# A change to a kernel

A Trainium2 kernel in Tile. Each change is traced through the code before it is run; then its result is given, and at the end why.

## The inputs

From the reference program:

~~~python
kernel_name = 'mk_decoder_preln_d2_seqx_r8_4de48b'
~~~

The reference program's inputs, by name, type and shape:

~~~text
x: float32 [64, 64, 256]
ctx_512: float32 [64, 64, 64]
L0_attn_norm_scale: float32 [256]
L0_attn_in_proj_w: float32 [256, 1284]
L0_attn_conv_weight: float32 [4, 512]
L0_attn_conv_bias: float32 [512]
L0_attn_A_log: float32 [4]
L0_attn_dt_bias: float32 [4]
L0_attn_D: float32 [512]
L0_attn_out_proj_w: float32 [512, 256]
L0_xattn_Wq: float32 [2048, 256]
L0_xattn_w_kc_q: float32 [16, 128, 192]
L0_xattn_w_kc_kv: float32 [16, 128, 64]
L0_xattn_W_qr: float32 [16, 192, 64]
L0_xattn_W_kr: float32 [16, 64, 64]
L0_xattn_Wo: float32 [256, 2048]
L0_ffn_Wr: float32 [256, 7]
L0_ffn_br: float32 [7]
L0_ffn_gate_bias: float32 [7]
L0_ffn_Wup: float32 [7, 256, 256]
L0_ffn_bup: float32 [7, 256]
L0_ffn_Wgate: float32 [7, 256, 256]
L0_ffn_bgate: float32 [7, 256]
L0_ffn_Wdown: float32 [7, 256, 256]
L0_ffn_bdown: float32 [7, 256]
L0_ffn_Wsu: float32 [256, 256]
L0_ffn_bsu: float32 [256]
L0_ffn_Wsg: float32 [256, 256]
L0_ffn_bsg: float32 [256]
L0_ffn_Wsd: float32 [256, 256]
L0_ffn_bsd: float32 [256]
L1_attn_time_decay: float32 [256]
L1_attn_time_first: float32 [256]
L1_attn_time_mix_key: float32 [1, 1, 256]
L1_attn_time_mix_value: float32 [1, 1, 256]
L1_attn_time_mix_receptance: float32 [1, 1, 256]
L1_attn_Wk: float32 [256, 256]
L1_attn_Wv: float32 [256, 256]
L1_attn_Wr: float32 [256, 256]
L1_attn_Wo: float32 [256, 256]
L1_ffn_gate_w: float32 [64, 256]
L1_ffn_mask_up_w: float32 [8, 256, 8]
L1_ffn_gate_proj_w: float32 [8, 176, 256]
L1_ffn_up_proj_w: float32 [8, 176, 256]
L1_ffn_down_proj_w: float32 [8, 256, 176]
L1_ffn_inv_map: int32 [8, 8]
~~~

## The kernel

This version passes the check below. Parts that the changes do not touch are left out, as marked.

~~~python
import concourse.bass as bass
import concourse.tile as tile
from concourse import mybir
F32 = mybir.dt.float32
I32 = mybir.dt.int32
AF = mybir.ActivationFunctionType
ALU = mybir.AluOpType
AX = mybir.AxisListType
PSUM = bass.MemoryType.PSUM
P = 128
D = 256
TB = 512
NT = TB // P
S = 64
NB = TB // S
NBLK = 8
STAGES = (0, 1, 2, 3, 4, 5)
# ... lines 18 to 20 left out
NEG = -1e38
def bc(ap, axis, n):
    ap = ap.unsqueeze(axis)
    shape = list(ap.shape)
    shape[axis] = n
    return ap.to_broadcast(shape)
class Net:
    def __init__(self, tc, io):
        self.tc, self.nc, self.io = tc, tc.nc, io
        self.wpools = {}
    def pool(self, name, side, bufs=1):
# ... lines 32 to 34 left out
    def setup(self):
        nc, io = self.nc, self.io
        self.cp = self.tc.alloc_tile_pool(name="const", bufs=1, side="left")
# ... lines 38 to 40 left out
        self.ident = self.cp.tile([P, P], F32, name="ident")
# ... lines 42 to 48 left out
    def mm(self, shape, name):
        return self.pp.tile(shape, F32, tag="mm", bufs=8 - 2 * self.n_big, name=name)
    def big(self, shape, name):
        return self.pp.tile(shape, F32, tag="big", bufs=self.n_big, name=name)
# ... lines 53 to 55 left out
    def stats(self, wk, blk):
        nc = self.nc
        st = wk.tile([P, NT, 6], F32, tag="ln_st", bufs=2, name="ln_st")
        mv = wk.tile([P, NT, 2], F32, tag="ln_mv", bufs=2, name="ln_mv")
# ... lines 60 to 64 left out
        rs = wk.tile([P, NT], F32, tag="ln_rs", bufs=2, name="ln_rs")
        nc.gpsimd.tensor_tensor(rs, ve, self.mhalf, ALU.pow)
        return mv, rs
    def neg_mean_times(self, wk, mv, rs, tag="ln_nm"):
        nm = wk.tile([P, NT], F32, tag=tag, bufs=2, name=tag)
# ... lines 70 to 76 left out
    def transposed(self, h):
        out = []
        for c in range(2):
            ps = self.mm([P, TB], "hT_ps")
# ... lines 81 to 84 left out
    def ln_T(self, wk, blk, eng):
        nc = self.nc
        mv, rs = self.stats(wk, blk)
        nm = self.neg_mean_times(wk, mv, rs)
        h = self.norm(wk, blk, rs, nm, eng)
        ps = self.transposed(h)
        hT = wk.tile([P, 2, TB], F32, tag="hT", bufs=2, name="hT")
        nc.scalar.copy(hT[:, 0], ps[0])
        nc.vector.tensor_copy(hT[:, 1], ps[1])
        return hT
    def add_to_x(self, n, ps):
        self.nc.vector.tensor_add(self.x[:, n], self.x[:, n], ps)
    def w_ssm(self, side):
        nc, io = self.nc, self.io
# ... lines 99 to 105 left out
        w["U"] = wp.tile([P, P], F32, name="ssm_U")
        self.load(w["U"], io["c_U"])
        w["L"] = wp.tile([P, P], F32, name="ssm_L")
# ... lines 109 to 117 left out
        for c in range(2):
            nc.vector.tensor_scalar(w["in"][:, c], w["in"][:, c], w["ns"][:, c:c + 1], None, ALU.mult)
        return w
    def softplus(self, wk, dt, raw):
# ... lines 122 to 126 left out
        nc.vector.scalar_tensor_tensor(ab, raw, -1.0, raw, ALU.mult, ALU.min)
        nc.scalar.activation(e, ab, AF.Exp)
        nc.vector.tensor_scalar(d, e, 2.0, None, ALU.add)
        nc.vector.reciprocal(d, d)
        nc.vector.tensor_mul(s, e, d)
        nc.vector.tensor_mul(z, s, s)
        nc.vector.tensor_scalar(p, z, 1.0 / 17, None, ALU.mult)
        for k in (15, 13, 11, 9, 7, 5, 3):
            nc.vector.scalar_tensor_tensor(p, p, 1.0 / k, z, ALU.add, ALU.mult)
# ... lines 136 to 142 stand in the diff
        r2 = wk.tile([P, NT], F32, tag="r2", bufs=2, name="r2")
        nc.vector.tensor_mul(r2, rs, rs)
        nc.vector.tensor_mul(r2, r2, mv[:, :, 1])
        nc.vector.tensor_scalar(r2, r2, RMS_EPS, None, ALU.add)
        rr = wk.tile([P, NT], F32, tag="rr", bufs=2, name="rr")
        nc.gpsimd.tensor_tensor(rr, r2, self.mhalf, ALU.pow)
        nc.vector.tensor_mul(rr, rr, rs)
        nr = self.neg_mean_times(wk, mv, rr, "ln_nr")
        h = self.norm(wk, blk, rr, nr, nc.gpsimd)
        r1 = wk.tile([P, NT], F32, tag="r1", bufs=2, name="r1")
        nc.vector.tensor_scalar(r1, rs, 1.0, None, ALU.add)
        ps = self.transposed(h)
        hT = wk.tile([P, 2, TB], F32, tag="hT", bufs=2, name="hT")
        nc.scalar.copy(hT[:, 0], ps[0])
        nc.vector.tensor_copy(hT[:, 1], ps[1])
        for t in range(NT):
            n = blk * NT + t
            nc.gpsimd.tensor_scalar(self.x[:, n], self.x[:, n], r1[:, t:t + 1], nm[:, t:t + 1], ALU.mult, ALU.add)
        def proj(col):
            ps = self.mm([P, TB], "proj")
            for c in range(2):
                te.matmul(ps, w["in"][:, c, col:col + P], hT[:, c], start=c == 0, stop=c == 1)
            return ps
        pdt = self.mm([P, NT, 4], "pdt")
        for t in range(NT):
            for c in range(2):
                te.matmul(pdt[:, t], hT[:, c, t * P:(t + 1) * P], w["in"][:, c, 1024:1028], start=c == 0, stop=c == 1)
        raw = wk.tile([P, NT, 4], F32, tag="raw", bufs=2, name="raw")
        nc.vector.tensor_add(raw, pdt, bc(w["dtb"], 1, NT))
        dt = wk.tile([P, NT, 4], F32, tag="dt", bufs=2, name="dt")
        self.softplus(wk, dt, raw)
        la = wk.tile([P, NT, 4], F32, tag="la", bufs=2, name="la")
        nc.vector.tensor_mul(la, dt, bc(w["A"], 1, NT))
        bT = wk.tile([P, TB], F32, tag="bT", bufs=2, name="bT")
# ... lines 177 to 185 stand in the diff
            nc.scalar.activation(acc, px, AF.Identity, bias=w["cb"][:, q:q + 1], scale=w["cw"][:, 3, q:q + 1])
            for k in (2, 1, 0):
                m = 3 - k
                nc.vector.scalar_tensor_tensor(acc[:, :, m:], px[:, :, :S - m], w["cw"][:, k, q:q + 1], acc[:, :, m:], ALU.mult, ALU.add)
            nc.scalar.activation(xs[:, q], acc.rearrange("p b s -> p (b s)"), AF.Silu)
# ... lines 191 to 224 stand in the diff
        w["q"] = wp.tile([P, 2, 16, S], F32, name="xa_q")
        w["vo"] = wp.tile([P, 8, D], F32, name="xa_vo")
        w["cos"] = wp.tile([P, S], F32, name="xa_cos")
        self.load(w["cos"], self.io["c_cos"])
        w["sin"] = wp.tile([P, S], F32, name="xa_sin")
        self.load(w["sin"], self.io["c_sin"])
        return w
    def prep_xattn(self, wk, w, g):
# ... lines 233 to 240 stand in the diff
        for c in range(2):
            self.load(kq[:, c], io["xa_kcqT"][c * 96:(c + 1) * 96, hs])
        qr = get("qr", [S, 4, 192])
        self.load(qr, io["xa_qrT"][:, hs])
        kr = get("kr", [S, 4, S])
        self.load(kr, io["xa_krT"][:, hs])
        kv = get("kv", [P, 4, S])
        self.load(kv, io["L0_xattn_w_kc_kv"].rearrange("h k d -> k h d")[:, hs])
        wo = get("wo", [P, 4, D])
        self.load(wo, io["xa_WoT"].rearrange("(h k) o -> k h o", k=P)[:, hs])
        py = self.mm([96, 2, 4, S], "xp_py")
        for j in range(4):
            for c in range(2):
                te.matmul(py[:, c, j], qr[:, j, c * 96:(c + 1) * 96], kr[:, j], start=True, stop=True)
        y = get("y", [96, 2, 4, S])
        nc.vector.tensor_copy(y, py)
        pz = self.mm([P, 4, S], "xp_pz")
        for j in range(4):
            for c in range(2):
                te.matmul(pz[:, j], kq[:, c, j], y[:, c, j], start=c == 0, stop=c == 1)
        z = get("z", [P, 4, S])
        nc.vector.tensor_copy(z, pz)
        pw = self.mm([P, 2, 4, S], "xp_pw")
        for j in range(4):
            for c in range(2):
                te.matmul(pw[:, c, j], wq[:, j, c * P:(c + 1) * P], z[:, j], start=True, stop=True)
        nc.vector.tensor_copy(w["q"][:, :, hs], pw)
        pv = self.mm([P, 2, D], "xp_pv")
        for j in range(4):
            te.matmul(pv[(j % 2) * S:(j % 2 + 1) * S, j // 2], kv[:, j], wo[:, j], start=True, stop=True)
        nc.vector.tensor_copy(w["vo"][:, 2 * g:2 * g + 2], pv)
    def xattn_kv(self, wk, w, blk):
        nc, te = self.nc, self.nc.tensor
        cv = self.io["ctx_512"].rearrange("b t d -> t b d")[:, blk * NB:(blk + 1) * NB]
        c2 = wk.tile([P, NB, S], F32, tag="c2", bufs=2, name="c2")
        for j in range(2):
            self.load(c2[j * S:(j + 1) * S], cv)
        a = wk.tile([P, NB, S], F32, tag="kva", bufs=1, name="kva")
        b = wk.tile([P, NB, S], F32, tag="kvb", bufs=1, name="kvb")
        nc.gpsimd.tensor_mul(a, c2, bc(w["cos"], 1, NB))
        hf = S // 2
        nc.gpsimd.tensor_mul(b[:, :, :hf], c2[:, :, hf:], bc(w["sin"][:, :hf], 1, NB))
        nc.gpsimd.tensor_mul(b[:, :, hf:], c2[:, :, :hf], bc(w["sin"][:, hf:], 1, NB))
        kv = wk.tile([P, NB, P], F32, tag="kv", bufs=2, name="kv")
        nc.gpsimd.memset(kv, 0.0)
        for j in range(2):
            r = slice(j * S, (j + 1) * S)
            nc.gpsimd.tensor_add(kv[r, :, r], a[r], b[r])
        ps = self.big([P, NB, P], "kvT_ps")
        for i in range(NB):
            te.transpose(ps[:, i], kv[:, i], self.ident)
# ... lines 292 to 338 stand in the diff
        w = dict(pool=wp)
        w["r"] = wp.tile([P, 2, 7], F32, name="moe_r")
        self.load(w["r"], io["L0_ffn_Wr"].rearrange("(c p) e -> p c e", p=P))
        for n, src in (("br", "L0_ffn_br"), ("gb", "L0_ffn_gate_bias"), ("rank", "c_rank")):
# ... lines 343 to 346 left out
        w["bu"], w["bg"] = vec[:, 0:16], vec[:, 16:32]
        w["bd"] = wp.tile([8, D], F32, name="moe_bd")
        self.load(w["bd"][0:7], io["L0_ffn_bdown"])
        self.load(w["bd"][7:8], io["L0_ffn_bsd"].unsqueeze(0))
        for n, a, b in (("u", "L0_ffn_Wup", "L0_ffn_Wsu"), ("g", "L0_ffn_Wgate", "L0_ffn_Wsg"), ("d", "L0_ffn_Wdown", "L0_ffn_Wsd")):
            w[n] = wp.tile([P, 8, 2, D], F32, name="moe_" + n)
# ... lines 353 to 356 left out
    def moe_route(self, wk, w, hT):
        nc, te, v = self.nc, self.nc.tensor, self.nc.vector
# ... lines 359 to 365 left out
        gate, bg, eq, oh, mask, s1 = t("gate"), t("bg"), t("eq"), t("oh"), t("mask"), t("s1", [P, NT])
        v.tensor_add(gate, pl[:, :, 0:7], bc(w["br"], 1, NT))
        v.tensor_add(bg, gate, bc(w["gb"], 1, NT))
        for k in range(2):
# ... lines 370 to 374 left out
            if k == 0:
                v.scalar_tensor_tensor(bg, mask, -3e38, bg, ALU.mult, ALU.add)
        v.tensor_add(mask, mask, oh)
        v.tensor_scalar(mask, mask, BIG, -BIG, ALU.mult, ALU.add)
        v.tensor_add(gate, gate, mask)
        v.tensor_reduce(s1, gate, AX.X, ALU.max)
        v.tensor_sub(gate, gate, bc(s1, 2, 7))
        nc.scalar.activation(gate, gate, AF.Exp)
        v.tensor_reduce(s1, gate, AX.X, ALU.add)
        v.reciprocal(s1, s1)
        pr = t("pr", [P, NT, 8])
        v.memset(pr[:, :, 7], 1.0)
        v.tensor_mul(pr[:, :, 0:7], gate, bc(s1, 2, 7))
        pt = self.mm([8, TB], "prT_ps")
        for i in range(NT):
            te.transpose(pt[:, i * P:(i + 1) * P], pr[:, i], self.ident)
# ... lines 391 to 427 stand in the diff
        w = dict(pool=wp)
        for n in "kvro":
            w[n] = wp.tile([P, 2, D], F32, name="wkv_" + n)
            self.load(w[n], io["L1_attn_W" + n].rearrange("(c p) n -> p c n", p=P))
# ... lines 432 to 434 left out
        nc.scalar.activation(w["td"], w["td"], AF.Exp)
        nc.vector.tensor_scalar(w["td"], w["td"], -1.0, None, ALU.mult)
        w["tdp"] = wp.tile([P, 2, NB, S + 1], F32, name="wkv_tdp")
        nc.vector.memset(w["tdp"], 0.0)
        for c in range(2):
# ... lines 440 to 468 stand in the diff
            return t
        def proj(n, t):
            ps = self.big([P, 2, TB], "p" + n)
            for m in range(2):
# ... lines 473 to 487 stand in the diff
        e1s, e2s, ev = padded("e1s", 0.0), padded("e2s", 0.0), padded("ev", 0.0)
        _, e1 = plain("e1")
        _, e2 = plain("e2")
        for c in range(2):
            q = slice(c * NB, (c + 1) * NB)
            td, tf = w["td"][:, c:c + 1], w["tf"][:, c:c + 1]
            v.scalar_tensor_tensor(e1s[:, q, 1:], mp[:, q], td, mc[:, q], ALU.add, ALU.subtract)
            v.scalar_tensor_tensor(e1[:, q], k[:, q], tf, mp[:, q], ALU.add, ALU.max)
            v.scalar_tensor_tensor(e2[:, q], k[:, q], tf, e1[:, q], ALU.add, ALU.subtract)
        gp.tensor_sub(e1, mp, e1)
        gp.tensor_sub(e2s[:, :, 1:], k, mc)
        for t in (e1s[:, :, 1:], e2s[:, :, 1:], e1, e2):
            nc.scalar.activation(t, t, AF.Exp)
        gp.tensor_mul(ev[:, :, 1:], e2s[:, :, 1:], vs)
        num = wk.tile([P, NQ, S + 1], F32, tag="wk_num", bufs=1, name="wk_num")
        den = wk.tile([P, NQ, S + 1], F32, tag="wk_den", bufs=1, name="wk_den")
        v.tensor_tensor_scan(flat(den), flat(e1s), flat(e2s), 0.0, ALU.mult, ALU.add)
        v.tensor_tensor_scan(flat(num), flat(e1s), flat(ev), 0.0, ALU.mult, ALU.add)
        _, dn = plain("dn")
        o, ov = plain("o", 2)
        v.tensor_mul(dn, e1, den[:, :, :S])
        v.tensor_add(dn, dn, e2)
        v.reciprocal(dn, dn)
        gp.tensor_mul(ov, e1, num[:, :, :S])
        gp.tensor_mul(e2, e2, vs)
# ... lines 513 to 522 stand in the diff
        wp = self.pool("w_gqa", side)
        w = dict(pool=wp)
# ... lines 525 to 543 stand in the diff
        self.load(c1, ctx.rearrange("b t d -> (b t) d").rearrange("(n p) d -> p n d", p=P)[:, blk * NT:(blk + 1) * NT])
# ... lines 545 to 551 stand in the diff
                gp.tensor_copy(vb[r, i, :, j, 0:8], c2[r, i].rearrange("p (q j d) -> p q j d", j=2, d=8)[:, :, j])
        pk = self.mm([S, TB], "pk")
        for t in range(NT):
            te.transpose(pk[:, t * P:(t + 1) * P], c1[:, t], self.ident)
        kT = wk.tile([S, TB], F32, tag="kT", bufs=2, name="kT")
# ... lines 557 to 605 stand in the diff
        w = dict(pool=wp)
        w["r"] = wp.tile([P, 2, S], F32, name="ffn_r")
        self.load(w["r"], io["ffn_rT"].rearrange("(c p) e -> p c e", p=P))
        w["gu"] = wp.tile([P, 8, 2, 352], F32, name="ffn_gu")
        w["d"] = wp.tile([88, 8, 2, D], F32, name="ffn_d")
        for g in range(8):
            self.load(w["gu"][:, g], io["ffn_guT"][g].rearrange("(c p) n -> p c n", p=P))
# ... lines 613 to 615 left out
        w["mgu"] = wp.tile([S, 8, 352], F32, name="ffn_mgu")
        idx = wp.tile([S, S], I32, name="ffn_idx")
        self.load(idx, io["L1_ffn_inv_map"].rearrange("g s -> (g s)").partition_broadcast(S))
        w["at"] = wp.tile([S, S], F32, name="ffn_at")
# ... lines 620 to 623 left out
        v.tensor_copy(w["at"], idx)
        v.tensor_scalar(neg, w["at"], 0.0, float(S), ALU.is_lt, ALU.mult)
        v.tensor_add(w["at"], w["at"], neg)
        v.tensor_scalar(w["at"], w["at"], 0.0, S - 1.0, ALU.max, ALU.min)
        v.tensor_scalar(w["at"], w["at"], row, None, ALU.is_equal)
        return w
    def prep_ffn(self, w):
        for g in range(8):
            ps = self.mm([S, 352], "mgu_ps")
            for c in range(2):
                self.nc.tensor.matmul(ps, w["mu"][:, g, c], w["gu"][:, g, c], start=c == 0, stop=c == 1)
            self.nc.vector.tensor_copy(w["mgu"][:, g], ps)
    def ffn_route(self, wk, w, hT):
        nc, te, v, gp = self.nc, self.nc.tensor, self.nc.vector, self.nc.gpsimd
        def t(n, s, bufs=2):
            return wk.tile(s, F32, tag="fr_" + n, bufs=bufs, name="fr_" + n)
        pl = self.mm([P, NT, S], "pl")
        for i in range(NT):
            for c in range(2):
                te.matmul(pl[:, i], hT[:, c, i * P:(i + 1) * P], w["r"][:, c], start=c == 0, stop=c == 1)
        s1, sc = t("s1", [P, NT]), t("sc", [P, NT, S])
        v.tensor_reduce(s1, pl, AX.X, ALU.max)
        v.tensor_sub(sc, pl, bc(s1, 2, S))
        nc.scalar.activation(sc, sc, AF.Exp)
        v.tensor_reduce(s1, sc, AX.X, ALU.add)
        v.reciprocal(s1, s1)
        v.tensor_mul(sc, sc, bc(s1, 2, S))
        m8, rest = t("m8", [P, NT, 8]), t("rest", [P, NT, S])
        for i in range(NT):
            v.max(m8[:, i], sc[:, i])
            v.match_replace(rest[:, i], m8[:, i], sc[:, i], 0.0)
        v.tensor_sub(sc, sc, rest)
        pt = self.mm([S, TB], "weT_ps")
        for i in range(NT):
            te.transpose(pt[:, i * P:(i + 1) * P], sc[:, i], self.ident)
        weT = t("weT", [S, TB])
        nc.scalar.copy(weT, pt)
        pf = self.mm([P, NT, S], "pf")
        for i in range(NT):
            te.matmul(pf[:, i], weT[:, i * P:(i + 1) * P], w["at"], start=True, stop=True)
        fl, z = t("fl", [P, NT * 8, 8]), t("z", [P, NT * 8, 8])
        v.tensor_copy(fl.rearrange("p (n g) s -> p n (g s)", g=8), pf)
        sca, mx = t("sca", [P, NT * 8]), t("mx", [P, NT * 8])
        v.tensor_reduce(sca, fl, AX.X, ALU.add)
        v.tensor_scalar(z, fl, 0.0, -1e9, ALU.is_equal, ALU.mult)
        v.tensor_add(fl, fl, z)
        v.tensor_reduce(mx, fl, AX.X, ALU.max)
        v.tensor_sub(fl, fl, bc(mx, 2, 8))
        nc.scalar.activation(fl, fl, AF.Exp)
        v.tensor_reduce(mx, fl, AX.X, ALU.add)
        v.reciprocal(mx, mx)
        v.tensor_mul(fl, fl, bc(mx, 2, 8))
        pm = self.mm([S, TB], "smT_ps")
        for i in range(NT):
            te.transpose(pm[:, i * P:(i + 1) * P], fl[:, i * 8:(i + 1) * 8].rearrange("p g s -> p (g s)"), self.ident)
# ... lines 679 to 716 stand in the diff
        for p in range(6):
            if p < 5:
# ... lines 719 to 733 stand in the diff
        self.cp.release()
def host_layout(inputs):
    import numpy as np
    a = {k: np.ascontiguousarray(np.asarray(v)) for k, v in inputs.items()}
# ... lines 738 to 743 left out
    def cols(*vs):
        return np.ascontiguousarray(np.concatenate([v.reshape(-1, P) for v in vs]).T)
# ... lines 746 to 761 left out
    same = (i[:, None] // S) == (i[None] // S)
# ... lines 763 to 781 left out
    arrays, io = {}, {}
    for name, a in host_layout(inputs).items():
        arrays[f"in_{name}_dram"] = a
        io[name] = nc.dram_tensor(f"in_{name}_dram", a.shape, mybir.dt.from_np(a.dtype), kind="ExternalInput").ap()
# ... lines 786 to 790 left out
~~~

## The check

Each version is built for the chip and then run in the instruction-level simulator with its race detector on. The run must end, and the outputs must be finite and agree with the reference within bounds. A version can fail by a data race, a semaphore race, a deadlock, NaN or inf, wrong values, a read of memory that it has not written, or a refusal by the build. The simulator fills memory that was never written with NaN and refuses most reads of bytes that still belong to an earlier tile. Tile gives a tile its slot at its first write; tiles of one tag take their slots in the order in which the code first writes them, while other ready work may be reordered; a deadlock over slots is found when the kernel is built.

## Change 1, to the kernel above

~~~diff
--- before.py
+++ after.py
@@ -136,7 +136,7 @@
         nc.vector.scalar_tensor_tensor(p, p, 1.0, s, ALU.add, ALU.mult)
         nc.vector.tensor_scalar(d, raw, 0.0, None, ALU.max)
         nc.vector.scalar_tensor_tensor(dt, p, 2.0, d, ALU.mult, ALU.add)
-    def ssm_block(self, wk, w, blk):
+    def ssm_front(self, wk, w, blk):
         nc, te = self.nc, self.nc.tensor
         mv, rs = self.stats(wk, blk)
         nm = self.neg_mean_times(wk, mv, rs)
@@ -177,9 +177,9 @@
         cT = wk.tile([P, TB], F32, tag="cT", bufs=2, name="cT")
         nc.scalar.copy(bT, proj(1028))
         nc.vector.tensor_copy(cT, proj(1156))
-        sg = wk.tile([P, 4, TB], F32, tag="sg", bufs=1, name="sg")
+        sg = wk.tile([P, 4, TB], F32, tag="sg", bufs=2, name="sg")
         xs = wk.tile([P, 4, TB], F32, tag="xs", bufs=2, name="xs")
-        g2 = wk.tile([P, 4, TB], F32, tag="g2", bufs=1, name="g2")
+        g2 = wk.tile([P, 4, TB], F32, tag="g2", bufs=2, name="g2")
         for q in range(4):
             px = proj(512 + q * P).rearrange("p (b s) -> p b s", s=S)
             acc = wk.tile([P, NB, S], F32, tag="acc", bufs=2, name="acc")
@@ -191,34 +191,40 @@
         for q in range(4):
             nc.scalar.activation(sg[:, q], proj(q * P), AF.Silu)
             nc.vector.scalar_tensor_tensor(g2[:, q], xs[:, q], w["D"][:, q:q + 1], sg[:, q], ALU.mult, ALU.mult)
-        for t in range(NT):
-            tok = slice(t * P, (t + 1) * P)
-            pcb = self.mm([P, P], "pcb")
-            te.matmul(pcb, bT[:, tok], cT[:, tok], start=True, stop=True)
-            cbm = wk.tile([P, P], F32, tag="cbm", bufs=2, name="cbm")
-            nc.vector.tensor_mul(cbm, pcb, w["U"])
-            ul = wk.tile([P, 4, P], F32, tag="ul", bufs=2, name="ul")
-            nc.gpsimd.tensor_mul(ul, bc(w["U"], 1, 4), bc(la[:, t], 2, P))
-            pld = self.mm([P, 4, P], "pld")
-            te.matmul(pld, w["L"], ul, start=True, stop=True)
-            m = wk.tile([P, 4, P], F32, tag="m", bufs=2, name="m")
-            nc.scalar.activation(m, pld, AF.Exp)
-            nc.gpsimd.tensor_mul(m, m, bc(cbm, 1, 4))
-            pxt = self.mm([P, 4, P], "pxt")
-            for q in range(4):
-                te.transpose(pxt[:, q], xs[:, q, tok], self.ident)
-            xdt = wk.tile([P, 4, P], F32, tag="xdt", bufs=2, name="xdt")
-            nc.vector.tensor_mul(xdt, pxt, bc(dt[:, t], 2, P))
-            py = self.mm([P, 4, P], "py")
-            for q in range(4):
-                te.matmul(py[:, q], xdt[:, q], m[:, q], start=True, stop=True)
-            y = wk.tile([P, 4, P], F32, tag="y", bufs=2, name="y")
-            nc.vector.tensor_mul(y, py, sg[:, :, tok])
-            nc.gpsimd.tensor_add(y, y, g2[:, :, tok])
-            po = self.mm([P, D], "po")
-            for q in range(4):
-                te.matmul(po, y[:, q], w["out"][:, q], start=q == 0, stop=q == 3)
-            self.add_to_x(blk * NT + t, po)
+        return dict(la=la, dt=dt, bT=bT, cT=cT, sg=sg, xs=xs, g2=g2)
+    def ssm_mix(self, wk, w, f, blk, t, st):
+        nc, te = self.nc, self.nc.tensor
+        tok = slice(t * P, (t + 1) * P)
+        pcb = self.mm([P, P], "pcb")
+        te.matmul(pcb, f["bT"][:, tok], f["cT"][:, tok], start=True, stop=True)
+        cbm = wk.tile([P, P], F32, tag="cbm", bufs=2, name="cbm")
+        nc.vector.tensor_mul(cbm, pcb, w["U"])
+        ul = wk.tile([P, 4, P], F32, tag="ul", bufs=2, name="ul")
+        nc.gpsimd.tensor_mul(ul, bc(w["U"], 1, 4), bc(f["la"][:, t], 2, P))
+        pld = self.mm([P, 4, P], "pld")
+        te.matmul(pld, w["L"], ul, start=True, stop=True)
+        m = st["m"] = wk.tile([P, 4, P], F32, tag="m", bufs=2, name="m")
+        nc.scalar.activation(m, pld, AF.Exp)
+        nc.gpsimd.tensor_mul(m, m, bc(cbm, 1, 4))
+        pxt = self.mm([P, 4, P], "pxt")
+        for q in range(4):
+            te.transpose(pxt[:, q], f["xs"][:, q, tok], self.ident)
+        xdt = st["xdt"] = wk.tile([P, 4, P], F32, tag="xdt", bufs=2, name="xdt")
+        nc.vector.tensor_mul(xdt, pxt, bc(f["dt"][:, t], 2, P))
+    def ssm_scan(self, wk, w, f, blk, t, st):
+        nc, te = self.nc, self.nc.tensor
+        tok = slice(t * P, (t + 1) * P)
+        py = self.mm([P, 4, P], "py")
+        for q in range(4):
+            te.matmul(py[:, q], st["xdt"][:, q], st["m"][:, q], start=True, stop=True)
+        y = st["y"] = wk.tile([P, 4, P], F32, tag="y", bufs=2, name="y")
+        nc.vector.tensor_mul(y, py, f["sg"][:, :, tok])
+        nc.gpsimd.tensor_add(y, y, f["g2"][:, :, tok])
+    def ssm_out(self, wk, w, f, blk, t, st):
+        po = self.mm([P, D], "po")
+        for q in range(4):
+            self.nc.tensor.matmul(po, st["y"][:, q], w["out"][:, q], start=q == 0, stop=q == 3)
+        self.add_to_x(blk * NT + t, po)
     def w_xattn(self, side):
         wp = self.pool("w_xattn", side)
         w = dict(pool=wp)
@@ -233,8 +239,7 @@
         nc, te, io = self.nc, self.nc.tensor, self.io
         hs = slice(4 * g, 4 * g + 4)
         def get(name, shape):
-            t = wk.tile(shape, F32, tag="xp_" + name, bufs=2, name="xp_" + name)
-            return t
+            return wk.tile(shape, F32, tag="xp_" + name, bufs=1, name="xp_" + name)
         wq = get("wq", [P, 4, D])
         self.load(wq, io["L0_xattn_Wq"].rearrange("(h k) c -> k h c", k=P)[:, hs])
         kq = get("kq", [96, 2, 4, P])
@@ -292,47 +297,53 @@
         kvT = wk.tile([P, NB, P], F32, tag="kvT", bufs=2, name="kvT")
         nc.scalar.copy(kvT, ps)
         return kv, kvT
-    def xattn_block(self, wk, w, blk):
+    def xattn_front(self, wk, w, blk):
         nc, te = self.nc, self.nc.tensor
         kv, kvT = self.xattn_kv(wk, w, blk)
         hT = self.ln_T(wk, blk, nc.vector)
         wq = w["q"].rearrange("p c h d -> p c (h d)")
-        qT = wk.tile([P, 8, TB], F32, tag="qT", bufs=1, name="qT")
+        qT = wk.tile([P, 8, TB], F32, tag="qT", bufs=2, name="qT")
         for hp in range(8):
             ps = self.mm([P, TB], "q_ps")
             for c in range(2):
                 te.matmul(ps, wq[:, c, hp * P:(hp + 1) * P], hT[:, c], start=c == 0, stop=c == 1)
             (nc.scalar.copy if hp % 2 else nc.vector.tensor_copy)(qT[:, hp], ps)
-        for t in range(NT):
-            sc = self.big([P, 16, S], "sc")
-            for hp in range(8):
-                for j in range(2):
-                    i = 2 * t + j
-                    te.matmul(sc[j * S:(j + 1) * S, 2 * hp:2 * hp + 2], qT[:, hp, i * S:(i + 1) * S], kvT[:, i], start=True, stop=True)
-            mx = wk.tile([P, 16], F32, tag="mx", bufs=2, name="mx")
-            nc.vector.tensor_reduce(mx, sc, AX.X, ALU.max)
-            p = wk.tile([P, 16, S], F32, tag="p", bufs=2, name="p")
-            nc.vector.tensor_sub(p, sc, bc(mx, 2, S))
-            nc.scalar.activation(p, p, AF.Exp)
-            sm = wk.tile([P, 16], F32, tag="sm", bufs=2, name="sm")
-            nc.vector.tensor_reduce(sm, p, AX.X, ALU.add)
-            nc.vector.reciprocal(sm, sm)
-            nc.gpsimd.tensor_mul(p, p, bc(sm, 2, S))
-            pt = self.big([P, 8, P], "pt")
-            for hp in range(8):
-                te.transpose(pt[:, hp], p[:, 2 * hp:2 * hp + 2].rearrange("p h t -> p (h t)"), self.ident)
-            pT = wk.tile([P, 8, P], F32, tag="pT", bufs=2, name="pT")
-            nc.scalar.copy(pT, pt)
-            cT = wk.tile([P, 8, P], F32, tag="ctxT", bufs=2, name="ctxT")
+        return dict(kv=kv, kvT=kvT, qT=qT)
+    def xattn_scores(self, wk, w, f, blk, t, st):
+        nc, te = self.nc, self.nc.tensor
+        sc = self.big([P, 16, S], "sc")
+        for hp in range(8):
             for j in range(2):
-                r = slice(j * S, (j + 1) * S)
-                pc = self.mm([P, 8, S], "pc")
-                te.matmul(pc, kv[:, 2 * t + j], pT[:, :, r], start=True, stop=True)
-                (nc.scalar.copy if j else nc.vector.tensor_copy)(cT[:, :, r], pc)
-            po = self.mm([P, D], "po")
-            for hp in range(8):
-                te.matmul(po, cT[:, hp], w["vo"][:, hp], start=hp == 0, stop=hp == 7)
-            self.add_to_x(blk * NT + t, po)
+                i = 2 * t + j
+                te.matmul(sc[j * S:(j + 1) * S, 2 * hp:2 * hp + 2], f["qT"][:, hp, i * S:(i + 1) * S], f["kvT"][:, i], start=True, stop=True)
+        mx = wk.tile([P, 16], F32, tag="mx", bufs=2, name="mx")
+        nc.vector.tensor_reduce(mx, sc, AX.X, ALU.max)
+        p = st["p"] = wk.tile([P, 16, S], F32, tag="p", bufs=2, name="p")
+        nc.vector.tensor_sub(p, sc, bc(mx, 2, S))
+        nc.scalar.activation(p, p, AF.Exp)
+        sm = wk.tile([P, 16], F32, tag="sm", bufs=2, name="sm")
+        nc.vector.tensor_reduce(sm, p, AX.X, ALU.add)
+        nc.vector.reciprocal(sm, sm)
+        nc.gpsimd.tensor_mul(p, p, bc(sm, 2, S))
+    def xattn_turn(self, wk, w, f, blk, t, st):
+        pt = self.big([P, 8, P], "pt")
+        for hp in range(8):
+            self.nc.tensor.transpose(pt[:, hp], st["p"][:, 2 * hp:2 * hp + 2].rearrange("p h t -> p (h t)"), self.ident)
+        pT = st["pT"] = wk.tile([P, 8, P], F32, tag="pT", bufs=2, name="pT")
+        self.nc.scalar.copy(pT, pt)
+    def xattn_values(self, wk, w, f, blk, t, st):
+        nc, te = self.nc, self.nc.tensor
+        cT = st["cT"] = wk.tile([P, 8, P], F32, tag="ctxT", bufs=2, name="ctxT")
+        for j in range(2):
+            r = slice(j * S, (j + 1) * S)
+            pc = self.mm([P, 8, S], "pc")
+            te.matmul(pc, f["kv"][:, 2 * t + j], st["pT"][:, :, r], start=True, stop=True)
+            (nc.scalar.copy if j else nc.vector.tensor_copy)(cT[:, :, r], pc)
+    def xattn_out(self, wk, w, f, blk, t, st):
+        po = self.mm([P, D], "po")
+        for hp in range(8):
+            self.nc.tensor.matmul(po, st["cT"][:, hp], w["vo"][:, hp], start=hp == 0, stop=hp == 7)
+        self.add_to_x(blk * NT + t, po)
     def w_moe(self, side):
         wp = self.pool("w_moe", side)
         io = self.io
@@ -391,37 +402,43 @@
         prT = t("prT", [8, TB])
         v.tensor_copy(prT, pt)
         return pr, prT
-    def moe_block(self, wk, w, blk):
-        nc, te = self.nc, self.nc.tensor
-        hT = self.ln_T(wk, blk, nc.gpsimd)
+    def moe_front(self, wk, w, blk):
+        hT = self.ln_T(wk, blk, self.nc.gpsimd)
         pr, prT = self.moe_route(wk, w, hT)
-        for e in range(8):
-            uT = wk.tile([P, 2, TB], F32, tag="uT", bufs=2, name="uT")
-            for m in range(2):
-                ps = self.mm([P, TB], "u_ps")
-                for c in range(2):
-                    te.matmul(ps, w["u"][:, e, c, m * P:(m + 1) * P], hT[:, c], start=c == 0, stop=c == 1)
-                k = 2 * e + m
-                nc.scalar.activation(uT[:, m], ps, AF.Identity, bias=w["bu"][:, k:k + 1])
-            gT = wk.tile([P, 2, TB], F32, tag="gT", bufs=2, name="gT")
-            for m in range(2):
-                ps = self.mm([P, TB], "g_ps")
-                for c in range(2):
-                    te.matmul(ps, w["g"][:, e, c, m * P:(m + 1) * P], uT[:, c], start=c == 0, stop=c == 1)
-                k = 2 * e + m
-                nc.scalar.activation(gT[:, m], ps, AF.Silu, bias=w["bg"][:, k:k + 1])
-                nc.gpsimd.tensor_mul(gT[:, m], gT[:, m], uT[:, m])
-            for t in range(NT):
-                n = blk * NT + t
-                tok = slice(t * P, (t + 1) * P)
-                ps = self.mm([P, D], "d_ps")
-                for c in range(2):
-                    te.matmul(ps, gT[:, c, tok], w["d"][:, e, c], start=c == 0, stop=c == 1 and e < 7)
-                if e < 7:
-                    nc.vector.scalar_tensor_tensor(self.x[:, n], ps, pr[:, t, e:e + 1], self.x[:, n], ALU.mult, ALU.add)
-                else:
-                    te.matmul(ps, prT[:, tok], w["bd"], start=False, stop=True)
-                    self.add_to_x(n, ps)
+        return dict(hT=hT, pr=pr, prT=prT)
+    def moe_up(self, wk, w, f, blk, e, st):
+        nc, te = self.nc, self.nc.tensor
+        uT = st["uT"] = wk.tile([P, 2, TB], F32, tag="uT", bufs=2, name="uT")
+        for m in range(2):
+            ps = self.mm([P, TB], "u_ps")
+            for c in range(2):
+                te.matmul(ps, w["u"][:, e, c, m * P:(m + 1) * P], f["hT"][:, c], start=c == 0, stop=c == 1)
+            k = 2 * e + m
+            nc.scalar.activation(uT[:, m], ps, AF.Identity, bias=w["bu"][:, k:k + 1])
+    def moe_gate(self, wk, w, f, blk, e, st):
+        nc, te = self.nc, self.nc.tensor
+        uT = st["uT"]
+        gT = st["gT"] = wk.tile([P, 2, TB], F32, tag="gT", bufs=2, name="gT")
+        for m in range(2):
+            ps = self.mm([P, TB], "g_ps")
+            for c in range(2):
+                te.matmul(ps, w["g"][:, e, c, m * P:(m + 1) * P], uT[:, c], start=c == 0, stop=c == 1)
+            k = 2 * e + m
+            nc.scalar.activation(gT[:, m], ps, AF.Silu, bias=w["bg"][:, k:k + 1])
+            nc.gpsimd.tensor_mul(gT[:, m], gT[:, m], uT[:, m])
+    def moe_down(self, wk, w, f, blk, e, st):
+        nc, te = self.nc, self.nc.tensor
+        for t in range(NT):
+            n = blk * NT + t
+            tok = slice(t * P, (t + 1) * P)
+            ps = self.mm([P, D], "d_ps")
+            for c in range(2):
+                te.matmul(ps, st["gT"][:, c, tok], w["d"][:, e, c], start=c == 0, stop=c == 1 and e < 7)
+            if e < 7:
+                nc.vector.scalar_tensor_tensor(self.x[:, n], ps, f["pr"][:, t, e:e + 1], self.x[:, n], ALU.mult, ALU.add)
+            else:
+                te.matmul(ps, f["prT"][:, tok], w["bd"], start=False, stop=True)
+                self.add_to_x(n, ps)
     def w_wkv(self, side):
         nc, io = self.nc, self.io
         wp = self.pool("w_wkv", side)
@@ -440,29 +457,28 @@
             nc.vector.tensor_scalar(w["tdp"][:, c], w["tdp"][:, c], w["td"][:, c:c + 1], None, ALU.add)
         nc.vector.memset(w["tdp"][:, :, :, 0:1], NEG)
         return w
-    def wkv_block(self, wk, w, blk):
+    def wkv_padded(self, wk, n, fill, bufs=1):
+        t = wk.tile([P, 2, NB, S + 1], F32, tag="wk_" + n, bufs=bufs, name="wk_" + n)
+        t = t.rearrange("p c b s -> p (c b) s")
+        self.nc.gpsimd.memset(t[:, :, 0:1], fill)
+        return t
+    def wkv_plain(self, wk, n, bufs=1):
+        t = wk.tile([P, 2, TB], F32, tag="wk_" + n, bufs=bufs, name="wk_" + n)
+        return t, t.rearrange("p c (b s) -> p (c b) s", s=S)
+    def wkv_front(self, wk, w, blk):
         nc, te, v, gp = self.nc, self.nc.tensor, self.nc.vector, self.nc.gpsimd
         mv, rs = self.stats(wk, blk)
         nm = self.neg_mean_times(wk, mv, rs)
         h = self.norm(wk, blk, rs, nm, gp)
         ps = self.transposed(h)
-        NQ = 2 * NB
-        def padded(n, fill, bufs=1):
-            t = wk.tile([P, 2, NB, S + 1], F32, tag="wk_" + n, bufs=bufs, name="wk_" + n)
-            t = t.rearrange("p c b s -> p (c b) s")
-            gp.memset(t[:, :, 0:1], fill)
-            return t
-        def plain(n, bufs=1):
-            t = wk.tile([P, 2, TB], F32, tag="wk_" + n, bufs=bufs, name="wk_" + n)
-            return t, t.rearrange("p c (b s) -> p (c b) s", s=S)
-        hp = padded("hp", 0.0, 2)
+        hp = self.wkv_padded(wk, "hp", 0.0, 2)
         cur, prv = hp[:, :, 1:], hp[:, :, :S]
         for c in range(2):
             nc.scalar.copy(cur[:, c * NB:(c + 1) * NB], ps[c].rearrange("p (b s) -> p b s", s=S))
-        _, d = plain("d")
+        _, d = self.wkv_plain(wk, "d")
         gp.tensor_sub(d, cur, prv)
         def mixed(j):
-            t, tv = plain("mix", 2)
+            t, tv = self.wkv_plain(wk, "mix", 2)
             for c in range(2):
                 q = slice(c * NB, (c + 1) * NB)
                 v.scalar_tensor_tensor(tv[:, q], d[:, q], w["m"][:, j, c:c + 1], prv[:, q], ALU.mult, ALU.add)
@@ -473,15 +489,24 @@
                 for c in range(2):
                     te.matmul(ps[:, m], w[n][:, c, m * P:(m + 1) * P], t[:, c], start=c == 0, stop=c == 1)
             return ps, ps.rearrange("p c (b s) -> p (c b) s", s=S)
+        kp = self.wkv_padded(wk, "k", NEG, 2)
+        nc.scalar.copy(kp[:, :, 1:], proj("k", mixed(0))[1])
+        _, vs = self.wkv_plain(wk, "v", 2)
+        nc.scalar.copy(vs, proj("v", mixed(1))[1])
+        r, rv = self.wkv_plain(wk, "r", 2)
+        nc.scalar.activation(r, proj("r", mixed(2))[0], AF.Sigmoid)
+        return dict(kp=kp, vs=vs, rv=rv)
+    def wkv_scan(self, wk, w, f, blk, i, st):
+        nc, v, gp = self.nc, self.nc.vector, self.nc.gpsimd
+        NQ = 2 * NB
+        kp, vs, rv = f["kp"], f["vs"], f["rv"]
+        k = kp[:, :, 1:]
+        def padded(n, fill):
+            return self.wkv_padded(wk, n, fill)
+        def plain(n, bufs=1):
+            return self.wkv_plain(wk, n, bufs)
         def flat(t):
             return t.rearrange("p q s -> p (q s)")
-        kp = padded("k", NEG)
-        k = kp[:, :, 1:]
-        nc.scalar.copy(k, proj("k", mixed(0))[1])
-        _, vs = plain("v")
-        nc.scalar.copy(vs, proj("v", mixed(1))[1])
-        r, rv = plain("r")
-        nc.scalar.activation(r, proj("r", mixed(2))[0], AF.Sigmoid)
         mx = wk.tile([P, NQ, S + 1], F32, tag="wk_mx", bufs=1, name="wk_mx")
         v.tensor_tensor_scan(flat(mx), w["tdp"].rearrange("p c b s -> p (c b s)"), flat(kp), NEG, ALU.add, ALU.max)
         mc, mp = mx[:, :, 1:], mx[:, :, :S]
@@ -513,10 +538,12 @@
         gp.tensor_add(ov, ov, e2)
         gp.tensor_mul(rv, rv, dn)
         gp.tensor_mul(ov, ov, rv)
+        st["o"] = o
+    def wkv_out(self, wk, w, f, blk, i, st):
         for t in range(NT):
             po = self.mm([P, D], "po")
             for c in range(2):
-                te.matmul(po, o[:, c, t * P:(t + 1) * P], w["o"][:, c], start=c == 0, stop=c == 1)
+                self.nc.tensor.matmul(po, st["o"][:, c, t * P:(t + 1) * P], w["o"][:, c], start=c == 0, stop=c == 1)
             self.add_to_x(blk * NT + t, po)
     def w_gqa(self, side):
         nc, io = self.nc, self.io
@@ -525,19 +552,19 @@
         w["mask"] = wp.tile([S, 8], F32, name="gqa_mask")
         self.load(w["mask"], io["c_kvmask"])
         w["k"] = []
-        for i in range(4):
+        for i in range(10):
             t = wp.tile([72, 8, S], F32, name=f"gqa_k{i}")
             self.load(t[S:72], io["c_kvrows"])
             w["k"].append(t)
         w["v"] = []
-        for i in range(2):
+        for i in range(3):
             t = wp.tile([P, NB, 4, 2, 9], F32, name=f"gqa_v{i}")
             nc.gpsimd.memset(t, 0.0)
             for j in range(2):
                 nc.gpsimd.memset(t[j * S:(j + 1) * S, :, :, j, 8:9], 1.0)
             w["v"].append(t)
         return w
-    def gqa_block(self, wk, w, blk):
+    def gqa_front(self, wk, w, blk):
         nc, te, v, gp = self.nc, self.nc.tensor, self.nc.vector, self.nc.gpsimd
         ctx = self.io["ctx_512"]
         c1 = wk.tile([P, NT, S], F32, tag="c1", bufs=2, name="c1")
@@ -545,7 +572,7 @@
         c2 = wk.tile([P, NB, S], F32, tag="c2", bufs=2, name="c2")
         for j in range(2):
             self.load(c2[j * S:(j + 1) * S], ctx.rearrange("b t d -> t b d")[:, blk * NB:(blk + 1) * NB])
-        vb = w["v"][blk % 2]
+        vb = w["v"][blk % len(w["v"])]
         for j in range(2):
             r = slice(j * S, (j + 1) * S)
             for i in range(NB):
@@ -557,49 +584,60 @@
         nc.scalar.copy(kT, pk)
         mv, rs = self.stats(wk, blk)
         nm = self.neg_mean_times(wk, mv, rs)
-        for t in range(NT):
-            n = blk * NT + t
-            kb = []
+        return dict(vb=vb, kT=kT, rs=rs, nm=nm)
+    def gqa_queries(self, wk, w, f, blk, t, st):
+        nc, te, gp = self.nc, self.nc.tensor, self.nc.gpsimd
+        rs, nm = f["rs"], f["nm"]
+        n = blk * NT + t
+        kb = st["kb"] = []
+        for j in range(2):
+            kt = w["k"][(2 * n + j) % len(w["k"])]
+            i = 2 * t + j
+            gp.tensor_mul(kt[0:S], bc(f["kT"][:, i * S:(i + 1) * S], 1, 8), bc(w["mask"], 2, S))
+            kb.append(kt.rearrange("p k t -> p (k t)"))
+        qa = st["qa"] = wk.tile([P, 4, 72], F32, tag="qa", bufs=2, name="qa")
+        xg = self.x[:, n].rearrange("p (k g d) -> p g k d", k=8, g=4)
+        for g in range(4):
+            gp.tensor_scalar(qa[:, g, 0:S].rearrange("p (k d) -> p k d", d=8), xg[:, g], rs[:, t:t + 1], nm[:, t:t + 1], ALU.mult, ALU.add)
+        pq = self.mm([S, 4, P], "pq")
+        for g in range(4):
+            te.transpose(pq[:, g], qa[:, g, 0:S], self.ident)
+        qT = st["qT"] = wk.tile([S, 4, P], F32, tag="qT", bufs=2, name="qT")
+        nc.scalar.copy(qT, pq)
+    def gqa_max(self, wk, w, f, blk, t, st):
+        for g in range(4):
+            sc = self.mm([P, 8, S], "sc")
             for j in range(2):
-                kt = w["k"][(2 * n + j) % 4]
-                i = 2 * t + j
-                gp.tensor_mul(kt[0:S], bc(kT[:, i * S:(i + 1) * S], 1, 8), bc(w["mask"], 2, S))
-                kb.append(kt.rearrange("p k t -> p (k t)"))
-            qa = wk.tile([P, 4, 72], F32, tag="qa", bufs=2, name="qa")
-            xg = self.x[:, n].rearrange("p (k g d) -> p g k d", k=8, g=4)
-            for g in range(4):
-                gp.tensor_scalar(qa[:, g, 0:S].rearrange("p (k d) -> p k d", d=8), xg[:, g], rs[:, t:t + 1], nm[:, t:t + 1], ALU.mult, ALU.add)
-            pq = self.mm([S, 4, P], "pq")
-            for g in range(4):
-                te.transpose(pq[:, g], qa[:, g, 0:S], self.ident)
-            qT = wk.tile([S, 4, P], F32, tag="qT", bufs=2, name="qT")
-            nc.scalar.copy(qT, pq)
-            for g in range(4):
-                sc = self.mm([P, 8, S], "sc")
-                for j in range(2):
-                    te.matmul(sc[j * S:(j + 1) * S], qT[:, g, j * S:(j + 1) * S], kb[j][0:S], start=True, stop=True)
-                v.tensor_reduce(qa[:, g, S:72], sc, AX.X, ALU.max, negate=True)
-            pq2 = self.mm([72, 4, P], "pq2")
-            for g in range(4):
-                te.transpose(pq2[:, g], qa[:, g], self.ident)
-            qT2 = wk.tile([72, 4, P], F32, tag="qT2", bufs=2, name="qT2")
-            v.tensor_copy(qT2, pq2)
-            po = self.mm([P, 4, 8, 9], "po")
-            for j in range(2):
-                r = slice(j * S, (j + 1) * S)
-                st = self.big([P, 4, 4, S], "st")
-                for kp in range(4):
-                    te.matmul(st[:, kp], kb[j][:, kp * P:(kp + 1) * P], qT2[:, :, r], start=True, stop=True)
-                pT = wk.tile([P, 4, 4, S], F32, tag="pT", bufs=2, name="pT")
-                nc.scalar.activation(pT, st, AF.Exp, scale=8.0 ** -0.5)
-                for kp in range(4):
-                    for g in range(4):
-                        te.matmul(po[r, g, 2 * kp:2 * kp + 2], pT[:, kp, g], vb[:, 2 * t + j, kp], start=True, stop=True)
-            rc = wk.tile([P, 4, 8], F32, tag="rc", bufs=2, name="rc")
-            v.reciprocal(rc, po[:, :, :, 8])
-            at = wk.tile([P, D], F32, tag="at", bufs=2, name="at")
-            v.tensor_mul(at.rearrange("p (k g d) -> p g k d", k=8, g=4), po[:, :, :, 0:8], bc(rc, 3, 8))
-            gp.tensor_add(self.x[:, n], self.x[:, n], at)
+                self.nc.tensor.matmul(sc[j * S:(j + 1) * S], st["qT"][:, g, j * S:(j + 1) * S], st["kb"][j][0:S], start=True, stop=True)
+            self.nc.vector.tensor_reduce(st["qa"][:, g, S:72], sc, AX.X, ALU.max, negate=True)
+    def gqa_turn(self, wk, w, f, blk, t, st):
+        pq = self.mm([72, 4, P], "pq2")
+        for g in range(4):
+            self.nc.tensor.transpose(pq[:, g], st["qa"][:, g], self.ident)
+        qT = st["qT2"] = wk.tile([72, 4, P], F32, tag="qT2", bufs=2, name="qT2")
+        self.nc.vector.tensor_copy(qT, pq)
+    def gqa_weights(self, wk, w, f, blk, t, st):
+        st["pT"] = []
+        for j in range(2):
+            ps = self.big([P, 4, 4, S], "st")
+            for kp in range(4):
+                self.nc.tensor.matmul(ps[:, kp], st["kb"][j][:, kp * P:(kp + 1) * P], st["qT2"][:, :, j * S:(j + 1) * S], start=True, stop=True)
+            pT = wk.tile([P, 4, 4, S], F32, tag="pT", bufs=4, name="pT")
+            self.nc.scalar.activation(pT, ps, AF.Exp, scale=8.0 ** -0.5)
+            st["pT"].append(pT)
+    def gqa_values(self, wk, w, f, blk, t, st):
+        te, v = self.nc.tensor, self.nc.vector
+        n = blk * NT + t
+        po = self.mm([P, 4, 8, 9], "po")
+        for j in range(2):
+            for kp in range(4):
+                for g in range(4):
+                    te.matmul(po[j * S:(j + 1) * S, g, 2 * kp:2 * kp + 2], st["pT"][j][:, kp, g], f["vb"][:, 2 * t + j, kp], start=True, stop=True)
+        rc = wk.tile([P, 4, 8], F32, tag="rc", bufs=2, name="rc")
+        v.reciprocal(rc, po[:, :, :, 8])
+        at = wk.tile([P, D], F32, tag="at", bufs=2, name="at")
+        v.tensor_mul(at.rearrange("p (k g d) -> p g k d", k=8, g=4), po[:, :, :, 0:8], bc(rc, 3, 8))
+        self.nc.gpsimd.tensor_add(self.x[:, n], self.x[:, n], at)
     def w_ffn(self, side):
         nc, te, io = self.nc, self.nc.tensor, self.io
         wp = self.pool("w_ffn", side)
@@ -679,38 +717,70 @@
         smT = t("smT", [S, TB])
         nc.scalar.copy(smT, pm)
         return sca, smT
-    def ffn_block(self, wk, w, blk):
+    def ffn_front(self, wk, w, blk):
+        hT = self.ln_T(wk, blk, self.nc.gpsimd)
+        sca, smT = self.ffn_route(wk, w, hT)
+        return dict(hT=hT, sca=sca, smT=smT, acc={})
+    def ffn_up(self, wk, w, f, blk, i, st):
         nc, te, v = self.nc, self.nc.tensor, self.nc.vector
-        hT = self.ln_T(wk, blk, nc.gpsimd)
-        sca, smT = self.ffn_route(wk, w, hT)
-        for t in range(NT):
-            n = blk * NT + t
-            tok = slice(t * P, (t + 1) * P)
-            acc = self.mm([P, D], "acc")
-            for g in range(0, 8, 2):
-                a = wk.tile([P, 2, 176], F32, tag="a", bufs=3, name="a")
-                for j in range(2):
-                    pg = self.mm([P, 352], "gu_ps")
-                    for c in range(2):
-                        te.matmul(pg, hT[:, c, tok], w["gu"][:, g + j, c], start=c == 0, stop=False)
-                    te.matmul(pg, smT[:, tok], w["mgu"][:, g + j], start=False, stop=True)
-                    k = t * 8 + g + j
-                    nc.scalar.activation(a[:, j], pg[:, 0:176], AF.Silu)
-                    v.scalar_tensor_tensor(a[:, j], a[:, j], sca[:, k:k + 1], pg[:, 176:352], ALU.mult, ALU.mult)
-                pa = self.mm([88, 2, 2, P], "aT_ps")
-                for j in range(2):
-                    for c in range(2):
-                        te.transpose(pa[:, j, c], a[:, j, c * 88:(c + 1) * 88], self.ident)
-                aT = wk.tile([88, 2, 2, P], F32, tag="aT", bufs=3, name="aT")
-                (nc.scalar.copy if g % 4 else v.tensor_copy)(aT, pa)
-                for j in range(2):
-                    for c in range(2):
-                        te.matmul(acc, aT[:, j, c], w["d"][:, g + j, c], start=g + j + c == 0, stop=g + j + c == 8)
-            self.add_to_x(n, acc)
+        t, g = divmod(i, 4)
+        tok = slice(t * P, (t + 1) * P)
+        a = st["a"] = wk.tile([P, 2, 176], F32, tag="a", bufs=3, name="a")
+        for j in range(2):
+            e = 2 * g + j
+            pg = self.mm([P, 352], "gu_ps")
+            for c in range(2):
+                te.matmul(pg, f["hT"][:, c, tok], w["gu"][:, e, c], start=c == 0, stop=False)
+            te.matmul(pg, f["smT"][:, tok], w["mgu"][:, e], start=False, stop=True)
+            nc.scalar.activation(a[:, j], pg[:, 0:176], AF.Silu)
+            v.scalar_tensor_tensor(a[:, j], a[:, j], f["sca"][:, t * 8 + e:t * 8 + e + 1], pg[:, 176:352], ALU.mult, ALU.mult)
+    def ffn_turn(self, wk, w, f, blk, i, st):
+        pa = self.mm([88, 2, 2, P], "aT_ps")
+        for j in range(2):
+            for c in range(2):
+                self.nc.tensor.transpose(pa[:, j, c], st["a"][:, j, c * 88:(c + 1) * 88], self.ident)
+        aT = st["aT"] = wk.tile([88, 2, 2, P], F32, tag="aT", bufs=3, name="aT")
+        (self.nc.scalar.copy if i % 2 else self.nc.vector.tensor_copy)(aT, pa)
+    def ffn_down(self, wk, w, f, blk, i, st):
+        t, g = divmod(i, 4)
+        n = blk * NT + t
+        if g == 0:
+            f["acc"][t] = self.mm([P, D], "acc")
+        for j in range(2):
+            for c in range(2):
+                self.nc.tensor.matmul(f["acc"][t], st["aT"][:, j, c], w["d"][:, 2 * g + j, c], start=g + j + c == 0, stop=g + j + c == 5)
+        if g == 3:
+            self.add_to_x(n, f["acc"][t])
+            self.nc.sync.dma_start(self.ov[:, n], self.x[:, n])
+    def phase(self, p, wk, w, front, n_items, ahead, stages, extra=None):
+        fs = {0: front(wk, w, 0)}
+        states = [{} for _ in range(NBLK * n_items)]
+        for k in range(NBLK * n_items + len(stages) - 1):
+            b, i = divmod(k, n_items)
+            if i == ahead and b + 1 < NBLK:
+                fs[b + 1] = front(wk, w, b + 1)
+            for d, stage in enumerate(stages):
+                if 0 <= k - d < len(states):
+                    b, i = divmod(k - d, n_items)
+                    stage(wk, w, fs[b], b, i, states[k - d])
+            if extra:
+                extra(wk, k)
     def run(self):
         self.setup()
+        self.ov = self.io["out"].rearrange("b s d -> (b s) d").rearrange("(n p) d -> p n d", p=P)
         loads = [self.w_ssm, self.w_xattn, self.w_moe, self.w_wkv, self.w_gqa, self.w_ffn]
-        blocks = [self.ssm_block, self.xattn_block, self.moe_block, self.wkv_block, self.gqa_block, self.ffn_block]
+        phases = [
+            (self.ssm_front, NT, 1, [self.ssm_mix, self.ssm_scan, self.ssm_out]),
+            (self.xattn_front, NT, 1, [self.xattn_scores, self.xattn_turn, self.xattn_values, self.xattn_out]),
+            (self.moe_front, 8, 4, [self.moe_up, self.moe_gate, self.moe_down]),
+            (self.wkv_front, 1, 0, [self.wkv_scan, self.wkv_out]),
+            (self.gqa_front, NT, 1, [self.gqa_queries, self.gqa_max, self.gqa_turn, self.gqa_weights, self.gqa_values]),
+            (self.ffn_front, 4 * NT, 8, [self.ffn_up, self.ffn_turn, self.ffn_down]),
+        ]
+        extras = {
+            0: lambda wk, k: k % NT == 2 and k < 4 * NT and self.prep_xattn(wk, w[1], k // NT),
+            4: lambda wk, k: k == 0 and self.prep_ffn(w[5]),
+        }
         side = ("left", "right")
         w = {0: loads[0](side[0])}
         self.load_rest_of_x()
@@ -719,15 +789,13 @@
                 w[p + 1] = loads[p + 1](side[(p + 1) % 2])
             self.open_psum((0, 2, 0, 2, 2, 0)[p])
             wk = self.pool(f"work{p}", side[p % 2])
-            for b in range(NBLK):
-                if p in STAGES:
-                    blocks[p](wk, w[p], b)
-                if p == 0 and b < 4:
-                    self.prep_xattn(wk, w[1], b)
-                if p == 4 and b == 0:
-                    self.prep_ffn(w[5])
+            if p in STAGES:
+                self.phase(p, wk, w[p], *phases[p], extras.get(p))
+            else:
+                for k in range(4 * NT):
+                    p in extras and extras[p](wk, k)
                 if p == 5:
-                    self.nc.sync.dma_start(self.io["out"].rearrange("b s d -> (b s) d").rearrange("(n p) d -> p n d", p=P)[:, b * NT:(b + 1) * NT], self.x[:, b * NT:(b + 1) * NT])
+                    self.nc.sync.dma_start(self.ov, self.x)
             wk.release()
             w[p]["pool"].release()
             self.pp.release()
~~~

### Trace

1. The hunks in diff order.
- ssm: `ssm_block` becomes front, mix, scan and out. Tags `sg` and `g2` go from 1 to 2 slots; `m`, `xdt` and `y` pass through `st`.
- prep_xattn: the `xp_*` tags drop to 1 slot.
- xattn: front, scores, turn, values, out. `qT` goes to 2; `kv` and `kvT` stay at 2; `p`, `pT` and `ctxT` stay at 2.
- moe: front, up, gate, down, with `uT` and `gT` at 2.
- wkv: front, scan, out, with `wk_k`, `wk_v` and `wk_r` at 2.
- gqa: five stages. `w["k"]` grows 4 to 10, `w["v"]` 2 to 3, and `pT` to 4 slots. `qa`, `qT` and `qT2` stay at 2.
- ffn: front, up, turn, down. `acc` lives across items, and the output DMA goes per token tile.
- `phase` and `run`: the new skewed loop.

2. The loop. At step k, `front(wk, w, b + 1)` is emitted when `i == ahead`. Then stage d runs on item k-d, newest item first. A tile made by stage d1 and last read by stage d2 is therefore still open when stage d1 makes the tile of d2-d1 items later, because stage d1 comes first within the step. That means d2-d1+1 tiles are open at once, unless the new one can wait without holding up the old one's reader.

3. ssm. `m` and `xdt` run from d=0 to d=1, so 2 are open with 2 slots. `y` runs from d=1 to d=2, again 2. Does the front of block b+1 find slots? It is emitted at k=4b+1. At b=1, k=5, block 0's last reader of `sg` and `g2` was `ssm_scan` of item 3, at step 4. Two slots suffice. The last front is block 7's, at k=25. Closed.

4. prep_xattn. The lambda fires at k=2, 6, 10 and 14 with g=0..3, which covers `hs` 0 to 16 as before. Each g finishes its reads before the next g loads, so 1 slot only serializes. The eight tags together shrink by 20 KiB (4+4+3+1+1+4+2+1), while `sg` and `g2` add 16 KiB. Phase 0 shrinks.

5. xattn. `p` (d 0 to 1), `pT` (1 to 2) and `ctxT` (2 to 3) each need 2 and have 2. Is `kv` enough? At k=5, the front of block 2 emits `nc.gpsimd.memset(kv, 0.0)`, wanting block 0's slot. Its last reader is `te.matmul(pc, f["kv"][:, 2 * t + j], ...)` of item 3, stage d=2, emitted later in step 5. So the memset waits for item 3's values.

Does that reader need anything held by the memset? `pc` is in tag "mm", behind the front's `hT_ps` and eight `q_ps`. Those need `hT`, `w["q"]` and x, not `kv`. The blocked chain is `kv`, `kvT_ps` (tag "big") and `kvT`. Item 3's `pT` came from a "big" tile written at step 4. `qT` of block 0 was last read by scores at step 3. Ready work may pass the blocked memset, so no cycle forms and the cost is only a stall.

6. moe. `uT` and `gT` each span one stage, so 2 slots serve. The front of block 1 comes at k=4 and of block 2 at k=12, while block 0's last `moe_down` (item 7) is at k=9. `hT` has 2 slots. The slot counts of `pr` and `prT` come from the helper in left-out lines 359 to 365, so they are not judged. In the first seven experts x is updated in emission order, as in the old loop, and the last expert adds the bias matmul before `add_to_x`.

7. wkv. With one item per block, step 0 emits front 0, front 1 and scan 0; step 1 emits front 2, scan 1 and out 0. `kp`, `vs` and `rv` of block 0 end with scan 0, before front 2. `wk_o` has 2 slots for scan k and out k-1. `kp[:, :, 0:1]` is filled by the gpsimd memset and the rest by the scalar copy, both before the scan's read. Closed.

8. gqa persistent buffers. `w["k"][(2 * n + j) % len(w["k"])]` comes back after 5 items. Item n is last read by `gqa_weights` at step n+3 and overwritten at step n+5. For `w["v"]`, block 3 writes index 0 at k=9; block 0's last values stage (item 3, d=4) is at step 7. Both are in order.

9. gqa tiles. `qT` spans d 0 to 1 and has 2. `qT2` spans 2 to 3 and has 2. `pT`, two per item, spans 3 to 4 and has 4. What about `qa`? It is made in `gqa_queries` (d=0), by `qa = st["qa"] = wk.tile([P, 4, 72], F32, tag="qa", bufs=2, name="qa")`. Its columns 64 to 71 are written in `gqa_max` (d=1), and it is read in `gqa_turn` (d=2) by `self.nc.tensor.transpose(pq[:, g], st["qa"][:, g], self.ident)`. Three are open, and there are two slots.

10. Can the third `qa` simply wait, as `kv` does? Step 0 writes qa(0). Step 1 writes qa(1), and `gqa_max` of item 0 completes qa(0). Step 2 emits queries(2), max(1), turn(0). The first write of qa(2) is `gp.tensor_scalar(qa[:, g, 0:S]...)`, and it needs a slot. qa(0) is held until turn(0) has transposed it, and qa(1) until turn(1), at step 3. So qa(2) waits for turn(0).

Turn(0) writes `pq = self.mm([72, 4, P], "pq2")`, a tile of tag "mm". In the code's order of that tag, step 2 has `pq` of queries(2), four `sc` of max(1), then `pq2` of turn(0). `pq` of item 2 is first written by `te.transpose(pq[:, g], qa[:, g, 0:S], self.ident)`, which reads qa(2).

Tiles of one tag take their first write in code order. So `pq2`(0) follows `pq`(2), `pq`(2) needs qa(2), qa(2) needs the release of qa(0), and that release needs the transpose into `pq2`(0). The ring is closed. Four "mm" slots (8 - 2*2) do not open it, since order rather than count binds, and reordering other ready work cannot break it. This differs from `kv`, whose blocked consumer lies in "big" while its reader lies in "mm".

11. ffn. `a` and `aT` span one stage with 3 slots. `f["acc"][t]` is created at g=0 and added at g=3, with `start` at 0 and `stop` at 3+1+1... that is, g=3, j=1, c=1, sum 5, reached only there. The store follows `add_to_x` of the same n. The front of block 2 is at k=24, and block 0's last `ffn_down` is at k=17. Closed.

12. Weighing. The `qa` ring is reached at step 2 of phase 4 on every schedule, and it is a cycle over slots, so the build should find it before any simulation. Nothing printed for the earlier phases fails first. The forecast is a deadlock.

Verdict before the run: it deadlocks (chance of passing: 5 in 100).

### Result

The version deadlocked.

~~~text
DeadlockException: Deadlock detected!
Tile c2_10683 (needed by I-10684, InstDMACopy from kernel.py::34) is waiting for a slot of tag 'c2' (without tag= or offset=, a tile's tag is its name) of pool 'work4' (bufs=2); all of that tag's slots are held by c2_10283, c2_9883.
Tile qa_9306 (needed by I-9307, InstTensorScalarPtr from kernel.py::601) is waiting for a slot of tag 'qa' (without tag= or offset=, a tile's tag is its name) of pool 'work4' (bufs=2); all of that tag's slots are held by qa_9186, qa_9276.
Tile ln_rs_9521 (needed by I-9522, InstTensorTensor from kernel.py::66) is waiting for a slot of tag 'ln_rs' (without tag= or offset=, a tile's tag is its name) of pool 'work4' (bufs=2); all of that tag's slots are held by ln_rs_9180, ln_rs_9270.
Tile ln_mv_10310 (needed by I-10312, InstBNStatsAggregate from kernel.py::62) is waiting for a slot of tag 'ln_mv' (without tag= or offset=, a tile's tag is its name) of pool 'work4' (bufs=2); all of that tag's slots are held by ln_mv_9510, ln_mv_9910.
Tile ln_st_11109 (needed by I-11111, InstBNStats from kernel.py::61) is waiting for a slot of tag 'ln_st' (without tag= or offset=, a tile's tag is its name) of pool 'work4' (bufs=2); all of that tag's slots are held by ln_st_10309, ln_st_10709.
Tile c1_10281 (needed by I-10282, InstDMACopy from kernel.py::34) is waiting for a slot of tag 'c1' (without tag= or offset=, a tile's tag is its name) of pool 'work4' (bufs=2); all of that tag's slots are held by c1_9481, c1_9881.
If the tiles on a line above must be live at the same time, raise bufs= for their tag or give some of them another tag.
  line 855, in kernel: with tile.TileContext(nc) as tc:
~~~

## Trying a fix

Steps 9 and 10 found this fault. The message's `qa_9306`, waiting with `bufs=2` on `qa_9186` and `qa_9276`, is the third `qa`. A repair can supply the third slot; the other five listed tags are likely held up behind that ring.

~~~diff
--- before.py
+++ after.py
@@ -596,5 +596,5 @@
             gp.tensor_mul(kt[0:S], bc(f["kT"][:, i * S:(i + 1) * S], 1, 8), bc(w["mask"], 2, S))
             kb.append(kt.rearrange("p k t -> p (k t)"))
-        qa = st["qa"] = wk.tile([P, 4, 72], F32, tag="qa", bufs=2, name="qa")
+        qa = st["qa"] = wk.tile([P, 4, 72], F32, tag="qa", bufs=3, name="qa")
         xg = self.x[:, n].rearrange("p (k g d) -> p g k d", k=8, g=4)
         for g in range(4):
~~~

With three slots, queries of item k takes the slot of item k-3, whose turn was emitted at step k-1, ahead of the new `pq`. The other gqa tags fit their spans: `qT` 2, `qT2` 2, `pT` 4, and the front's tiles are read last before the next front but one. The cost is 1152 bytes per partition, small beside the printed tiles. What remains is a fault that the deadlock hid; phase 5's `a`, `aT` and `acc` counts close. Chance of passing: 88 in 100.

The patched version passed the check.

The pass confirms that a third slot for `qa` ends the deadlock and that phase 5 held no further fault that the check finds; the patched version was not run on a chip. The patch cures the fault for the check. It keeps all five skewed stages and adds no order, giving up only 1152 bytes per partition. No other printed tag needs the same mend.

## Why change 1 failed

The deciding rule is the check's own: tiles of one tag take their first write in the order in which the code writes them, so a tile cannot go ahead of one that waits. Before the change, `gqa_block` used the same `bufs=2` but emitted the `pq2` transposes of one item before the next item's `qa`. The reader that frees a slot therefore always stood ahead of the tile that wanted it.

On a chip. The build stops while the instructions are being ordered, so no program exists and nothing reaches a chip.

The trace in hindsight. The forecast of a deadlock was right, and steps 9 and 10 decided it. Step 6 left the slot counts of `pr` and `prT` open because the helper is not printed; step 11 cleared the ffn phase. The patched version's pass settles both as far as the check goes. It also agrees with step 5, that the blocked `kv` memset closes no ring.

To carry over. When a loop body is split into skewed stages that emit the newest item first, count the stages from a tile's creation to its last read, and give its tag that distance plus one slots for each tile of the tag that an item makes: `pT`, two per item over one stage, has four. If there are fewer, check whether the waiting tile feeds a tile that stands, in a shared tag's order, before one that the slot's last reader needs. Where it feeds none, as with `kv`, the wait alone closes no such ring.
